# A change to a kernel

A Trainium2 kernel in raw Bass. Each change is traced through the code before it is run; then its result is given, and at the end why.

## The inputs

From the reference program:

~~~python
kernel_name = 'mk_flamingo_gated_d2_seqx_r4_80f387'
~~~

The reference program's inputs, by name, type and shape:

~~~text
x: float32 [8, 112, 512]
ctx_2048: float32 [8, 375, 512]
g_xattn: float32 [2]
g_ffn: float32 [2]
L0_xattn_decay: float32 []
L0_xattn_W_in: float32 [512, 512]
L0_xattn_b_in: float32 [512]
L0_xattn_W_out: float32 [512, 512]
L0_xattn_b_out: float32 [512]
L0_xattn_gamma: float32 [512]
L0_xattn_beta: float32 [512]
L0_ffn_router_w: float32 [32, 512]
L0_ffn_gate_w: float32 [32, 192, 512]
L0_ffn_up_w: float32 [32, 192, 512]
L0_ffn_down_w: float32 [32, 512, 192]
L1_xattn_W_fc: float32 [512, 512]
L1_xattn_b_fc: float32 [512]
L1_xattn_W_q: float32 [512, 512]
L1_xattn_b_q: float32 [512]
L1_xattn_W_k: float32 [512, 512]
L1_xattn_b_k: float32 [512]
L1_xattn_W_v: float32 [512, 512, 1, 1]
L1_xattn_b_v: float32 [512]
L1_ffn_w_router: float32 [2, 512]
L1_ffn_w_fc: float32 [2, 2048, 512]
L1_ffn_w_proj: float32 [2, 512, 2048]
~~~

## The kernel

This version passes the check below. Parts that the changes do not touch are left out, as marked.

~~~python
from contextlib import ExitStack
import numpy as np
import concourse.bass as bass
from concourse import mybir
F32 = mybir.dt.float32
F32R = mybir.dt.float32r
BF16 = mybir.dt.bfloat16
I32 = mybir.dt.int32
U32 = mybir.dt.uint32
ACT = mybir.ActivationFunctionType
ALU = mybir.AluOpType
AX = mybir.AxisListType
B, S, T, D = 8, 112, 375, 512
N = B * S
P = 128
KD = D // P
E0, TOP, I0 = 32, 4, 192
E1, HID = 2, 2048
# ... lines 19 to 25 stand in the diff
SCALE = 1.0 / float(np.sqrt(DG))
NB0 = (N * TOP + E0 * (P - 1)) // P
NB0 += NB0 % 2
NP0 = NB0 // 2
NPL = E0 // 2
NB1 = (N + E1 * (P - 1)) // P
IH = I0 // 2
CH = 256
NCH = HID // CH
HK = CH // P
GU = KD * 2 * I0
RW0 = GU + 2 * D
NR0 = 4
RW1 = E1 * 2 * KD * CH
PIECES = 4
PW = RW1 // PIECES
C_BIN, C_BFC, C_BQ, C_BK, C_GX, C_GF, C_DEC, C_PID = 0, 4, 8, 12, 16, 18, 20, 21
NCOL = 24
FILLS = (NB0 - E0) // 4 * 16
T_LAST, T_DONE = 62, 64
A_X = 0
A_K = A_X + B * D
A_V = A_K + B * KD * T
A_W = A_V + 3 * B * D
A_WFC, A_WQ, A_WK, A_WV = (A_W + i * KD * D for i in range(4))
A_SUP = A_WV + KD * D
A_C = A_SUP + KD * T + 4
A_Z = A_C + 2 * KD * D
# ... lines 54 to 60 stand in the diff
A_REF = A_WK
A_QT = A_C
A_CH = A_W
A_WP = A_K
A_XH = A_WP + 4 * RW1
A_L1 = A_XH + NB1 * D
A_Y1 = A_Z + 4 * D
A_XL = A_Y1 + NB1 * D
def build(nc, x_in, ctx_in, wfc_in, wq_in, wk_in, wv_in, win_in, wout_in, cols_in, gamma_in, beta_in,
          bout_in, bv_in, rw0_in, rw1_in, gu_in, dn_in, ch_in, ident_in, sel_in, iota_in, tri_in, ones_in, out):
    h0_dram = nc.dram_tensor("h0_rows", [N, D], F32, kind="Internal").ap()
    y0_dram = nc.dram_tensor("y0_slots", [NB0 * P, D], F32, kind="Internal").ap()
    h1_dram = nc.dram_tensor("h1_rows", [N, D], F32, kind="Internal").ap()
    y1_dram = nc.dram_tensor("y1_slots", [NB1 * P, D], F32, kind="Internal").ap()
    out_rows = out.rearrange("b s d -> s b d")
    with ExitStack() as ctx:
        def sb(name, shape, dt=F32):
            return ctx.enter_context(nc.sbuf_tensor(name, shape, dt))
        def sem(name):
            return ctx.enter_context(nc.semaphore(name))
        arena_at = -(-nc.sbuf_base // 32) * 32
        arena = sb("arena", [P, A_END])
        assert nc.sbuf_base - arena_at == 4 * A_END, (nc.sbuf_base, arena_at, A_END)
        def at(off, words, parts=P):
            return arena[0:parts, off:off + words]
        def parts_at(name, off, words, dt=F32R):
            return nc.alloc_sbuf_tensor_at(name, [P, words], dt, offset=arena_at + 4 * off)
        w_at = (A_WFC, A_WK, A_WV)
# ... lines 89 to 95 stand in the diff
        c_lo_end = parts_at("ctx_lo_end", A_C + 2 * KD * TE, TE)[:, :]
# ... lines 97 to 103 stand in the diff
        ctx_rows = c_f32[:, :].rearrange("p (b k t) -> p b k t", b=B, k=KD)
        hT = parts_at("turned", A_HT, KD * N, F32)[:, :].rearrange("p (k n) -> p k n", k=KD)
        refT = parts_at("ref", A_REF, KD * N, F32)[:, :].rearrange("p (k n) -> p k n", k=KD)
        decay = parts_at("decay_rows", A_HT, 5 * T, F32)
        ones_row, k_row, r_row, *prod_rows = (decay[:, i * T:(i + 1) * T] for i in range(5))
        x = at(A_X, B * D, S).rearrange("p (b d) -> p b d", b=B)
        ctxk = at(A_K, B * KD * T).rearrange("p (b k t) -> p b k t", b=B, k=KD)
        vals = at(A_V, 3 * B * D, TC).rearrange("p (c d) -> p c d", d=D)
        w_in = at(A_C, KD * D).rearrange("p (k d) -> p k d", k=KD)
        w_out = at(A_C + KD * D, KD * D).rearrange("p (k d) -> p k d", k=KD)
        z = at(A_Z, B * D, S).rearrange("p (b d) -> p b d", b=B)
        gamma = at(A_FREE, D, S)
        beta = at(A_FREE + D, D, S)
        bout = at(A_FREE + 2 * D, D, B)
        sel = at(A_FREE + 3 * D, B * S).rearrange("p (b s) -> p b s", b=B)
        bv = at(A_BV, D, S)
        summ = at(A_HT + 5 * T, D)
        zero_rows = at(A_HT + 5 * T + D, D)
        lg0 = at(A_C + (2 * KD + 1) * TE, B * E0, S).rearrange("p (b e) -> p b e", b=B)
        assert RW0 <= 2 * KD * TE and (2 * KD + 1) * TE + B * E0 <= A_CST - A_C
        z1 = at(A_SUP, D, S)
        hT1 = at(A_SUP + D, KD * S).rearrange("p (k s) -> p k s", k=KD)
        lg1 = at(A_SUP + D + KD * S, B * E1, S).rearrange("p (b e) -> p b e", b=B)
        iota = at(A_CST, P)
        tri = at(A_CST + P, S // 2, S).bitcast(BF16)
        ones_b = at(A_CST + P + S // 2, P // 2, S).bitcast(BF16)
        tile_no = at(A_CST + P + S // 2 + P // 2, B * TOP, S)
# ... lines 131 to 145 left out
        lidx = sb("lidx", [P, NB0 + 2], U32)
        slot_u = sb("slot_u", [S, B * TOP], U32)
        wt = sb("wt", [S, B * TOP])
# ... lines 149 to 155 left out
        names = """ld_kv ld_wfc ld_wk ld_wv ld_ctx1 ld_ctx ld_x ld_sum ld_cst ld_small ld_bv gates_ready u_done kv_mm kv_ev
            ch_ready s1_mm s1_ready sum_mm sum_ready bc_mm y_added beta_ready bv_ready z_ready x_based veps_ready rstd_ready h_ready h_stored
            tr_mm tr_ev lg_mm lg_ev ediff_ready eexp_ready ready_m rank_mm ready_r list_mm list_ready dve_done
            pool_done w_ready x0_landed x1_landed t_mm t_ev u_mm silu_done h_mul h_mm h_ev d_mm y_ev y0_stored y1_stored
# ... lines 160 to 162 left out
            lidx_copied idx_seen zeros_ready bq_ready zero_ready filled summ_zeroed warm pt2_ev ld_wq whi_made wlo_made w_back chi_ready clo_ready sup_ev slo_ready""".split()
# ... lines 164 to 166 left out
        def dispatch_views(E, C, NB):
            pairs = B * C
            off = [A_Z]
            def take(words, parts=S):
                a = off[0]
                off[0] += words
                assert off[0] <= A_FREE
# ... lines 174 to 201 left out
        disp0 = dispatch_views(E0, TOP, NB0)
        disp1 = dispatch_views(E1, 1, NB1)
        assert disp0["cmp_ok"] and disp1["cmp_ok"]
        def pair(off, words, parts=P):
            return [at(off + i * words, words, parts) for i in range(2)]
        xg = pair(A_Z, D)
        xT = [a.rearrange("p (k n) -> p k n", k=KD) for a in pair(A_Z + 2 * D, D)]
        sg = pair(A_Z + 4 * D, I0)
        hm = pair(A_Z + 4 * D + 2 * I0, I0)
        hmT = [a.rearrange("p (k n) -> p k n", k=2) for a in pair(A_Z + 4 * D + 4 * I0, 2 * P, IH)]
        yb = pair(A_Z + 4 * D + 4 * I0 + 4 * P, D)
        g0 = [at(a, D, S) for a in A_G0]
        ring = arena[:, :]
        A_AT = A_Z
# ... lines 216 to 224 left out
        assert A_QB + 4 * KD * S <= A_END
# ... lines 226 to 238 left out
        assert A_L1 + 10 * CH <= A_W and A_XL + NB1 * D <= A_END
# ... lines 240 to 257 left out
        def _(sp):
# ... lines 259 to 272 left out
            load(w_out, wout_in.rearrange("p (k d) -> p k d", k=KD), q.ld_sum)
            load(gamma, gamma_in, q.ld_sum)
            load(beta, beta_in, q.ld_sum)
            load(bout, bout_in, q.ld_sum)
            load(sel, sel_in.rearrange("p (b s) -> p b s", b=B), q.ld_sum)
            load(ident[:], ident_in, q.ld_small)
            load(rw0[:], rw0_in, q.ld_small)
            load(rw1[:], rw1_in, q.ld_small)
            sp.wait_ge(q.zero_ready, 1)
            slots = y0_dram.rearrange("(j p) d -> p j d", p=P)
            zeros4 = zero_rows.rearrange("p (o d) -> p o d", o=1).to_broadcast([P, 4, D])
            for j in range(E0, NB0, 4):
                sp.dma_start(slots[:, j:j + 4], zeros4).then_inc(q.filled, 16)
            sp.wait_ge(q.sum_mm, 1)
            load(iota, iota_in[:, 0:P], q.ld_cst)
            load(tile_no, iota_in[0:S, P:P + B * TOP], q.ld_cst)
            load(tri, tri_in, q.ld_cst)
            load(ones_b, ones_in, q.ld_cst)
            for t in range(B):
                sp.wait_ge(q.h_ready, t + 1)
                sp.dma_start(h0_dram[t * S:(t + 1) * S, :], z[:, t]).then_inc(q.h_stored, 16)
            landed = [q.w0_landed, q.w1_landed, q.w2_landed, q.w3_landed]
            def load_expert(e, slot):
                dst = at(A_RING[slot], GU)
                sp.dma_start(dst, gu_in[bass.ds(e, 1)].rearrange("e p n -> (e p) n")).then_inc(landed[slot], 16)
# ... lines 298 to 312 stand in the diff
            def next_expert(e, slot, rounds):
                ahead = (slot + NR0 - 1) % NR0
                sp.wait_ge(landed[ahead], rounds)
                sp.sem_inc(q.w_ready, 1)
                done = sp.value_load(table[0:1, bass.ds(e + T_DONE, 1)], min_val=2, max_val=NB0 + 1)
                sp.wait_ge(q.d_mm, done)
                load_expert(e + NR0, slot)
            with sp.Fori(0, (E0 - NR0) // NR0) as i:
                for slot in range(NR0):
                    next_expert(i * NR0 + slot, slot, i * 32 + (32 if slot == 0 else 64))
            for e in range((E0 - NR0) // NR0 * NR0, E0 - NR0):
                next_expert(e, e % NR0, 32 * ((e + NR0 - 1) // NR0 + 1))
            sp.wait_ge(landed[(E0 - 1) % NR0], 32 * ((E0 - 1) // NR0 + 1))
            sp.sem_inc(q.w_ready, 1)
            sp.wait_ge(q.d_mm, last_pair(sp) * 2 + 3)
            load(bv, bv_in, q.ld_bv)
            def load_chunk(c):
                for a in range(2):
                    w = RW1 // 2
                    sp.dma_start(w1[:, c % 2 * RW1 + a * w:c % 2 * RW1 + (a + 1) * w], ch_in[c, :, a * w:(a + 1) * w]
                                 ).then_inc((q.c0_landed, q.c1_landed)[c % 2], 16)
            staged = (q.qk0_landed, q.qk1_landed)
            def stage_kv(b, par):
                s = staged[par]
                sp.dma_start(kb[par], ctxk[:, bass.ds(b, 1)].rearrange("p b k t -> p (b k) t")).then_inc(s, 16)
                sp.dma_start(vb[par], vals[:, bass.ds(b * 3, 3)]).then_inc(s, 16)
            def stage_q(b, par):
# ... lines 340 to 364 left out
            for b in range(B - 2, B):
                store_normalized(b)
            for c in range(NCH):
                sp.wait_ge((q.c0_landed, q.c1_landed)[c % 2], 32 * (c // 2 + 1))
                sp.sem_inc(q.ch_ready, 1)
                if c + 2 < NCH:
                    sp.wait_ge(q.wlo_ready, PIECES * (c + 1))
                    load_chunk(c + 2)
            for j in range(NB1):
                sp.wait_ge(q.y1_ev, NB1 * (NCH - 1) + j + 1)
                sp.dma_start(y1_dram[j * P:(j + 1) * P, :], y1[:, j]).then_inc(q.y1_done, 16)
            for t in range(B):
                sp.wait_ge(q.out_ready, t + 1)
                sp.dma_start(out_rows[:, t], x[:, t]).then_inc(q.out_stored, 16)
            sp.wait_ge(q.out_stored, 16 * B)
        @block.gpsimd
        def _(pool):
            pool.memset(zero_rows, 0.0).then_inc(q.zero_ready, 1)
            pool.memset(summ, 0.0).then_inc(q.summ_zeroed, 1)
            pool.memset(mhalf[:], -0.5).then_inc(q.pool_done, 1)
            pool.wait_ge(q.pool_done, 1)
            def root(n):
                pool.wait_ge(q.veps_ready, n + 1)
                pool.tensor_tensor(rstd[:], veps[:], mhalf[:], ALU.pow).then_inc(q.rstd_ready, 1)
            root(0)
# ... lines 390 to 398 stand in the diff
                n = (KD - 1) * T
                pool.tensor_tensor(c_lo_end, c_f32[:, mid:mid + TE], c_hi[:, n:n + TE], ALU.subtract
                                   ).then_inc(q.clo_ready, 1)
                pool.wait_ge(q.clo_ready, SPLIT.index(b) * 2 + 1)
                pool.tensor_tensor(c_lo[:, lo:lo + n + 1], c_f32[:, lo:lo + n + 1], c_hi[:, 0:n + 1], ALU.subtract
                                   ).then_inc(q.clo_ready, 1)
            def sup_rests(b):
                for n in range(KD):
                    pool.wait_ge(q.sup_ev, SPLIT.index(b) * KD + n + 1)
                    pool.wait_ge(q.kv_ev, b * 11 + n + 1)
                    e = slice(n * TE, (n + 1) * TE)
                    pool.tensor_tensor(s_lo[:, e], s_f32[:, e], s_hi[:, e], ALU.subtract).then_inc(q.slo_ready, 1)
            weight_rest(0)
            pool.wait_ge(q.beta_ready, 1)
            for t in range(B):
                pool.tensor_tensor(x[:, t], x[:, t], beta, ALU.add).then_inc(q.x_based, 1)
            weight_rest(1)
            ctx_rest(2)
            root(1)
            sup_rests(2)
            weight_rest(2)
            ctx_rest(3)
            root(2)
# ... lines 422 to 430 stand in the diff
            def gather(par, bufs, rows):
                pool.indirect_dma_start(out=bufs[par], out_offset=None, in_=rows,
                                        in_offset=bass.IndirectOffsetOnAxis(ap=idxb[:, par:par + 1], axis=0)
                                        ).then_inc(landed[par], 16)
            pool.wait_ge(q.list_ready, 1)
            pool.wait_ge(q.h_stored, 16 * B)
            for par in range(2):
                token_column(par, par)
                pool.wait_ge(q.lidx_copied, par + 1)
                gather(par, xg, h0_dram)
            def gather_pair(i):
                for par in range(2):
                    pool.wait_ge(q.t_mm, i * 2 + (par - 1))
                    token_column(i * 2 + par, par)
                    pool.wait_ge(q.lidx_copied, i * 2 + (par + 1))
                    pool.sem_inc(q.idx_seen, 1)
                    gather(par, xg, h0_dram)
            last = last_pair(pool)
            with pool.Fori(1, NPL + 1) as i:
                gather_pair(i)
            further_pairs(pool, last, gather_pair, ahead=1)
            for par in range(2):
                pool.wait_ge(landed[par], last * 16 + 32)
            gath = [q.gath0, q.gath1, q.gath2, q.gath3, q.gath4, q.gath5, q.gath6, q.gath7]
            pool.wait_ge(q.y0_stored, last * 16 + 16)
            pool.wait_ge(q.y1_stored, last * 16 + 16)
            pool.sem_inc(q.idx_seen, 1)
            for n in range(B * TOP):
# ... lines 459 to 465 left out
            for t in range(B):
                pool.tensor_tensor(x[:, t], x[:, t], bv, ALU.add).then_inc(q.x_based, 1)
# ... lines 468 to 479 left out
            assert A_WP + 2 * RW1 <= A_K + (B - 2) * KD * T
# ... lines 481 to 493 left out
            pool.wait_ge(q.list_ready, 2)
# ... lines 495 to 502 left out
            for t in range(B):
                pool.indirect_dma_start(out=g1[t], out_offset=None, in_=y1_dram,
                                        in_offset=bass.IndirectOffsetOnAxis(ap=slot_u[:, t:t + 1], axis=0)
                                        ).then_inc(gath[t], 16)
        @block.scalar
        def _(act):
            act.wait_ge(q.ld_kv, 48)
            act.activation(gates[:, 4:5], cols[:, C_DEC:C_DEC + 1], ACT.Sigmoid).then_inc(q.gates_ready, 1)
            act.activation(gates[:, 0:4], cols[:, C_GX:C_GX + 4], ACT.Tanh).then_inc(q.gates_ready, 1)
            def kv(b, behind={}, split=False):
                bank = [0, 1, 2, 3, 4, 5, 0, 1, 2, 3, 4]
                for n in range(11):
                    act.wait_ge(q.kv_mm, b * 11 + (n + 1))
                    src = ps[:, bank[n], 0:T]
                    if n < KD and split:
                        src, bias = ps[:, bank[n], 0:TE], cols[:, C_BFC + n:C_BFC + n + 1]
                        act.activation(s_f32[:, n * TE:(n + 1) * TE], src, ACT.Relu, bias=bias).then_inc(q.sup_ev, 1)
                        ins = act.activation(s_hi[:, n * TE:(n + 1) * TE], src, ACT.Relu, bias=bias)
                    elif n < KD:
                        ins = act.activation(sup[:, n], src, ACT.Relu, bias=cols[:, C_BFC + n:C_BFC + n + 1])
                    elif n < 2 * KD:
                        m = n - KD
                        if m == 0:
                            act.wait_ge(q.u_done, b * KD + KD)
                        ins = act.activation(ctxk[:, bass.ds(b, 1), m].rearrange("p b t -> p (b t)"), src,
# ... lines 528 to 533 stand in the diff
                    if n in behind:
                        behind[n]()
            def weight_round(i):
                act.activation(w_hi[i], w_f32[i], ACT.Copy).then_inc(q.whi_made, 1)
            def ctx_round(b):
                act.activation(c_hi[:, 0:KD * T + 1], c_f32[:, b * KD * T:(b + 1) * KD * T + 1], ACT.Copy
                               ).then_inc(q.chi_ready, 1)
            def first_ctx_round():
                act.wait_ge(q.sum_mm, 1)
                act.wait_ge(q.ld_ctx, 16 * (B - 2))
                ctx_round(SPLIT[0])
# ... lines 545 to 556 stand in the diff
                act.activation(sg[par], ps[:, 2 + par, 0:I0], ACT.Silu).then_inc(q.silu_done, 1)
            def y_out(j, par, i):
                act.wait_ge(q.d_mm, j + 2)
                if i is not None:
                    act.wait_ge(stored[par], i * 16)
                act.activation(yb[par], ps[:, 6 + par, :], ACT.Copy).then_inc(q.y_ev, 1)
                act.wait_ge(q.y_ev, j + 1)
                act.dma_start(y0_dram[bass.ds(j * P, P), :], yb[par]).then_inc(stored[par], 16)
            act.activation(table_warm[:], gates[:, 0:1], ACT.Silu).then_inc(q.warm, 1)
            act.wait_ge(q.filled, FILLS)
            silu(0, 0)
            silu(1, 1)
            for par in range(2):
                silu(2 + par, par)
                y_out(par, par, None)
            def act_pair(i):
                for par in range(2):
                    silu(i * 2 + par, par)
                    y_out(i * 2 + (par - 2), par, i - 1)
            last = last_pair(act)
            with act.Fori(2, NPL) as i:
                act_pair(i)
            further_pairs(act, last, act_pair)
            for par in range(2):
                y_out(last * 2 + par, par, last)
            with act.Fori(6, B) as b:
                kv(b)
# ... lines 584 to 664 left out
        def _(pe):
            def kv(b, ahead={}):
                bank = [0, 1, 2, 3, 4, 5, 0, 1, 2, 3, 4]
                last = [7, 8, 9, 10, 11, 6]
                first = isinstance(b, int) and b == 0
                for n in range(11):
                    if n in ahead:
                        ahead[n]()
                    if n >= 6:
                        pe.wait_ge(q.kv_ev, b * 11 + (n - 5))
                    elif not first:
                        pe.wait_ge(q.kv_ev, b * 11 + (last[n] - 11))
                    for k in range(KD):
                        if n < KD:
                            o = ps[:, bank[n], 0:T]
                            w = wfc[:, k, n * P:(n + 1) * P]
                            r = ctx_rows[:, b, k]
                        else:
                            if first and k == 0 and n in (KD, 2 * KD):
                                pe.wait_ge(q.ld_wk if n == KD else q.ld_wv, 16)
                            if n == KD:
                                pe.wait_ge(q.kv_ev, b * 11 + (k + 1))
                            if n < 2 * KD:
                                m = n - KD
                                o, w, r = ps[:, bank[n], 0:T], wk[:, k, m * P:(m + 1) * P], sup[:, k]
                            else:
                                c = n - 2 * KD
                                o, w, r = ps[0:TC, bank[n], :], sup[:, k, c * TC:(c + 1) * TC], wv[:, k]
                        ins = pe.matmul(o, w, r, start=(k == 0), stop=(k == KD - 1))
                    ins.then_inc(q.kv_mm, 1)
            def kv_split(b, ahead={}):
                bank = [0, 1, 2, 3, 4, 5, 0, 1, 2, 3, 4]
                at_split = SPLIT.index(b)
# ... lines 698 to 707 left out
                for n in range(KD):
                    step_ahead(n)
                    free(n)
                    for k in range(KD):
# ... lines 712 to 714 left out
                        pe.matmul(o, w(w_hi[0], k, n), hi, start=(k == 0), stop=False)
                        pe.matmul(o, w(w_lo[0], k, n), hi, start=False, stop=False)
                        ins = pe.matmul(o, w(w_hi[0], k, n), lo, start=False, stop=(k == KD - 1))
                    ins.then_inc(q.kv_mm, 1)
                def keys_hi(n):
                    step_ahead(n)
                    free(n)
                    for k in range(KD):
# ... lines 723 to 725 left out
                        pe.matmul(ps[:, bank[n], 0:TE], w(w_hi[1], k, n - KD), hi, start=(k == 0), stop=False)
                        pe.matmul(ps[:, bank[n], 0:TE], w(w_lo[1], k, n - KD), hi, start=False, stop=False)
                def keys_lo(n):
                    for k in range(KD):
                        pe.wait_ge(q.slo_ready, at_split * KD + k + 1)
                        ins = pe.matmul(ps[:, bank[n], 0:TE], w(w_hi[1], k, n - KD), s_lo[:, k * TE:(k + 1) * TE],
                                        start=False, stop=(k == KD - 1))
                    ins.then_inc(q.kv_mm, 1)
# ... lines 734 to 740 left out
                for n in range(2 * KD, 11):
# ... lines 742 to 744 left out
                    for k in range(KD):
                        o = ps[0:TC, bank[n], :]
                        rows = slice(k * TE + c * TC, k * TE + (c + 1) * TC)
                        pe.matmul(o, s_hi[:, rows], w_hi[2][:, k * D:(k + 1) * D], start=(k == 0), stop=False)
                        pe.matmul(o, s_lo[:, rows], w_hi[2][:, k * D:(k + 1) * D], start=False, stop=False)
                        ins = pe.matmul(o, s_hi[:, rows], w_lo[2][:, k * D:(k + 1) * D], start=False,
                                        stop=(k == KD - 1))
                    ins.then_inc(q.kv_mm, 1)
# ... lines 753 to 796 left out
                    ins = pe.matmul(ps[:, 7, 0:E], ones_b, mm[:, t], start=(t == 0), stop=(t == B - 1))
                ins.then_inc(q.rank_mm, 1)
            def token_list(n, v, pairs, NB):
                pe.wait_ge(q.ready_r, n + 1)
                for c in range(pairs):
                    ins = pe.matmul(ps[:, 6, 0:2 * NB], v["rm"][:, c], v["q2"][:, c].rearrange("p a j -> p (a j)"),
                                    start=(c == 0), stop=(c == pairs - 1))
                ins.then_inc(q.list_mm, 1)
            pe.wait_ge(q.ld_kv, 48)
            kv(0, {1: lambda: pe.wait_ge(q.ld_wfc, 16)})
            pe.wait_ge(q.ld_ctx1, 16)
            kv(1, {3: summary_in, 6: summary_out,
                   **{7 + i: lambda i=i: [spread(t) for t in (2 * i, 2 * i + 1)] for i in range(B // 2)}})
            pe.wait_ge(q.ld_ctx, 16 * (B - 2))
            kv_split(2)
            kv_split(3, {t: lambda t=t: (t == 0 and pe.wait_ge(q.ld_small, 48), routed(t)) for t in range(B + 1)})
            kv_split(4, {4: lambda: (pe.wait_ge(q.ld_cst, 64), ranks(0, disp0, E0))})
            landed = (q.x0_landed, q.x1_landed)
            def blk_t(j, par, i):
                pe.wait_ge(landed[par], i * 16 + 16)
                if not isinstance(j, int) or j >= 2:
                    pe.wait_ge(q.t_ev, j - 1)
                for k in range(KD):
                    ins = pe.transpose(ps[:, par, k * P:(k + 1) * P], xg[par][:, k * P:(k + 1) * P], ident[:])
                ins.then_inc(q.t_mm, 1)
# ... lines 822 to 829 stand in the diff
                if not isinstance(j, int) or j >= 2:
                    pe.wait_ge(q.h_mul, j - 1)
                for k in range(KD):
                    ins = pe.matmul(ps[:, 2 + par, 0:2 * I0], xT[par][:, k], ring[:, bass.ds(off + k * 2 * I0, 2 * I0)],
                                    start=(k == 0), stop=(k == KD - 1))
                ins.then_inc(q.u_mm, 1)
            def blk_h(j, par):
                pe.wait_ge(q.h_mul, j + 1)
                if not isinstance(j, int) or j >= 2:
                    pe.wait_ge(q.h_ev, j - 1)
                for k in range(2):
                    ins = pe.transpose(ps[0:IH, 4 + par, k * P:(k + 1) * P], hm[par][:, k * IH:(k + 1) * IH], ident[:])
                ins.then_inc(q.h_mm, 1)
            def blk_d(j, par, off, free=None):
                pe.wait_ge(q.h_ev, j + 1)
                if free is not None:
                    pe.wait_ge(q.y_ev, free)
                elif not isinstance(j, int) or j >= 2:
                    pe.wait_ge(q.y_ev, j - 1)
                for k in range(2):
                    ins = pe.matmul(ps[:, 6 + par, :], hmT[par][:, k], ring[0:IH, bass.ds(off + GU + k * D, D)],
                                    start=(k == 0), stop=(k == 1))
                ins.then_inc(q.d_mm, 1)
            def place(j):
                return pe.value_load(table2[0:1, bass.ds(j, 1)], min_val=min(A_RING), max_val=max(A_RING))
            def step(j, par, i, h=True, d=True):
                e = pe.value_load(table[0:1, bass.ds(j, 1)], min_val=0, max_val=E0 - 1)
                off = place(j)
                pe.wait_ge(q.w_ready, e + 1)
                blk_up(j, par, off)
                if h:
                    blk_h(j - 1, 1 - par)
                blk_t(j + 1, 1 - par, i + par)
                if d:
                    blk_d(j - 2, par, place(j - 2))
            pe.wait_ge(q.list_ready, 1)
            pe.wait_ge(q.kv_ev, 11 * 6)
            step(0, 0, 0, h=False, d=False)
            step(1, 1, 0, d=False)
            step(2, 0, 1)
            step(3, 1, 1)
            last = last_pair(pe)
            def pe_pair(i):
                for par in range(2):
                    step(i * 2 + par, par, i)
            with pe.Fori(2, NPL) as i:
                pe_pair(i)
            further_pairs(pe, last, pe_pair)
            def end_t():
                pe.wait_ge(q.t_ev, last * 2 + 3)
            def end_h():
                blk_h(last * 2 + 1, 1)
            def end_d(par):
                pe.wait_ge(q.silu_done, last * 2 + 2)
                pe.wait_ge(q.h_mul, last * 2 + 2)
# ... lines 885 to 890 stand in the diff
            for t in range(B):
                if t >= 2:
                    pe.wait_ge(q.tr_ev, B + t - 1)
                transposes(1, t)
            pe.wait_ge(q.tr_ev, 2 * B)
            for n in range(16):
                m, half = n % 4, n // 4 % 2
                if n >= 4:
                    pe.wait_ge(q.ref_ev, n - 3)
                if n == 8:
                    pe.wait_ge(q.ld_wq, 16)
                if n == 12:
                    pe.wait_ge(q.ref_ev, 8)
                w, r = (wfc, hT) if n < 8 else (wq, refT)
                for k in range(KD):
                    ins = pe.matmul(ps[:, n % 4, 0:448], w[:, k, m * P:(m + 1) * P], r[:, k, half * 448:half * 448 + 448],
                                    start=(k == 0), stop=(k == KD - 1))
                ins.then_inc(q.ref_mm, 1)
            for t in range(B):
                if t >= 2:
                    pe.wait_ge(q.rt_add, t - 1)
                for k in range(KD):
                    ins = pe.transpose(ps[0:S, 4 + t % 2, k * P:(k + 1) * P], refT[:, k, t * S:(t + 1) * S], ident[:])
                ins.then_inc(q.rt_mm, 1)
            landed_qk = (q.qk0_landed, q.qk1_landed)
# ... lines 916 to 987 left out
            pe.sem_inc(q.o_done, 2)
# ... lines 989 to 1001 left out
            token_list(1, disp1, B, NB1)
            pe.wait_ge(q.list_ready, 2)
            def block_rows(j):
                pe.wait_ge((q.gath0, q.gath1, q.gath2, q.gath3, q.gath4, q.gath5, q.gath6, q.gath7)[j],
                           16 * (B * TOP // 8 + 1))
# ... lines 1007 to 1012 left out
            def products(out, steps, rows, off, width, done):
# ... lines 1014 to 1020 left out
                ins.then_inc(done, 1)
# ... lines 1022 to 1065 left out
        def _(dve):
# ... lines 1067 to 1071 left out
            def layer_stats(rows):
# ... lines 1073 to 1078 left out
                dve.tensor_scalar(veps[:], mv[:, :, 1], EPS, None, ALU.add).then_inc(q.veps_ready, 1)
# ... lines 1080 to 1088 left out
            chain(dve.tensor_tensor_scan(r_row, k_row, ones_row, 0.0, ALU.mult, ALU.add))
            chain(dve.tensor_reduce(gates[:, 5:6], r_row, AX.X, ALU.add))
            dve.tensor_scalar(bq[:], cols[:, C_BQ:C_BQ + KD], SCALE, None, ALU.mult).then_inc(q.bq_ready, 1)
            chain(dve.tensor_scalar(bC[:], cols[:, C_BIN:C_BIN + KD], gates[:, 5:6], None, ALU.mult))
            def decayed(b):
                for k in range(KD):
# ... lines 1095 to 1097 left out
                    dve.tensor_tensor_reduce(prod_rows[n % 2], ctx_rows[:, b, k], r_row, 1.0, 0.0, ALU.mult, ALU.add,
# ... lines 1099 to 1112 left out
            dve.tensor_tensor(s1T[:], ps[:, 6, 0:KD * B].rearrange("p (k b) -> p k b", k=KD),
                              bC[:].rearrange("p (k o) -> p k o", o=1).to_broadcast([P, KD, B]), ALU.add
# ... lines 1115 to 1117 left out
            dve.scalar_tensor_tensor(out=summ[0:B], in0=ps[0:B, 7, :], scalar=1.0 / T, in1=bout, op0=ALU.mult, op1=ALU.add
                                     ).then_inc(q.sum_ready, 1)
            for t in range(B):
                dve.wait_ge(q.bc_mm, t + 1)
                dve.wait_ge(q.z_ready, t + 1)
                dve.tensor_tensor(z[:, t], z[:, t], ps[0:S, 6 + t % 2, :], ALU.add).then_inc(q.y_added, 1)
# ... lines 1124 to 1131 left out
            for t in range(B):
                ins = dve.scalar_tensor_tensor(out=x[:, t], in0=z[:, t], scalar=rstd[:, t:t + 1], in1=x[:, t],
                                               op0=ALU.mult, op1=ALU.add)
# ... lines 1135 to 1150 left out
            def sort(n, v, E, C, NB, meanwhile=None):
# ... lines 1152 to 1154 left out
                chain(dve.tensor_scalar(v["cnti"], ps[:, 7, 0:E], float(P - 1), None, ALU.add))
# ... lines 1156 to 1160 left out
                chain(dve.tensor_tensor_scan(v["cum"], v["ones"], v["nb"], 0.0, ALU.mult, ALU.add))
# ... lines 1162 to 1164 left out
                chain(dve.tensor_tensor(slot, ps[0:S, 6, 0:B * E].rearrange("p (b e) -> p b e", b=B),
                                        v["base"][0:S].rearrange("p (o e) -> p o e", o=1).to_broadcast([S, B, E]),
                                        ALU.add))
# ... lines 1168 to 1171 left out
                chain(dve.tensor_reduce(v["sk"], v["pick"].rearrange("p (c e) -> p c e", e=E), AX.X, ALU.add))
# ... lines 1173 to 1181 left out
                chain(dve.tensor_reduce(v["eb"][0:1], v["cmp"], AX.X, ALU.add))
                chain(dve.tensor_scalar(v["eb"][0:1], v["eb"][0:1], float(E - 1), None, ALU.min))
                chain(dve.tensor_copy(table[0:1, 0:NB], v["eb"][0:1]))
                if n == 0:
                    chain(dve.tensor_scalar(table[0:1, T_DONE:T_DONE + E], v["cum"][0:1], 1.0, None, ALU.add))
# ... lines 1187 to 1191 left out
                    chain(dve.tensor_scalar(t0i, table[0:1, 0:NB], NR0 - 1, None, ALU.bitwise_and))
                    chain(dve.tensor_copy(v["eb"][0:1], t0i))
                    t0 = v["la"][0:1]
                    chain(dve.tensor_scalar(t0, v["eb"][0:1], 0.0, float(A_RING[0]), ALU.is_equal, ALU.mult))
                    for r in range(1, NR0):
                        chain(dve.tensor_scalar(v["slot"][0:1, 0:NB], v["eb"][0:1], float(r), float(A_RING[r]),
                                                ALU.is_equal, ALU.mult))
                        chain(dve.tensor_tensor(t0, t0, v["slot"][0:1, 0:NB], ALU.add))
# ... lines 1200 to 1206 left out
                tn = tile_no.rearrange("p (c o) -> p c o", o=1 if C == TOP else TOP)[:, :, 0:1]
# ... lines 1208 to 1212 left out
                dve.wait_ge(q.list_mm, n + 1)
                chain(dve.tensor_scalar(v["la"], ps[:, 6, 0:NB], float(S), None, ALU.mult))
                dve.tensor_tensor(lidx[:, 0:NB], v["la"], ps[:, 6, NB:2 * NB], ALU.add).then_inc(q.list_ready, 1)
            dve.memset(lidx[:, NB0:NB0 + 2], 0)
            v = disp0
            dve.wait_ge(q.filled, FILLS)
            logits(0, 0, E0, lg0)
            dve.wait_ge(q.h_stored, 16 * B)
            for t in range(B):
                ins = dve.max(v["m8"][:, t], lg0[:, t])
            chain(ins)
            for t in range(B):
                ins = dve.max_index(v["i8"][:, t], v["m8"][:, t], lg0[:, t])
            chain(ins)
            dve.tensor_copy(v["idf"].rearrange("p (b k) -> p b k", b=B), v["i8"][:, :, 0:TOP])
            chain(dve.tensor_copy(v["sk"][:, 0:B].rearrange("p (b o) -> p b o", o=1), v["m8"][:, :, 0:1]))
            dve.tensor_tensor(v["m8"][:, :, 0:TOP], v["m8"][:, :, 0:TOP],
                              v["sk"][:, 0:B].rearrange("p (b o) -> p b o", o=1).to_broadcast([S, B, TOP]),
                              ALU.subtract).then_inc(q.ediff_ready, 1)
            dve.wait_ge(q.ld_cst, 64)
            oh = v["oh"].rearrange("p (c e) -> p c e", e=E0)
            chain(dve.tensor_tensor(oh, iota[0:S, 0:E0].rearrange("p (o e) -> p o e", o=1).to_broadcast([S, B * TOP, E0]),
                                    v["idf"].rearrange("p (c o) -> p c o", o=1).to_broadcast([S, B * TOP, E0]),
                                    ALU.is_equal))
# ... lines 1237 to 1243 stand in the diff
                chain(dve.reciprocal(veps[:], veps[:]))
                chain(dve.tensor_scalar(veps[:], veps[:], gf0, None, ALU.mult))
                chain(dve.tensor_tensor(wt3, wt3, veps[:].rearrange("p (b o) -> p b o", o=1).to_broadcast([S, B, TOP]),
                                        ALU.mult))
            sort(0, v, E0, TOP, NB0, meanwhile=choice_weights)
            def t_ev(j, par):
                dve.wait_ge(q.t_mm, j + 1)
                dve.tensor_copy(xT[par].rearrange("p k n -> p (k n)"), ps[:, par, :]).then_inc(q.t_ev, 1)
            def mul(j, par):
                dve.wait_ge(q.silu_done, j + 1)
                dve.tensor_tensor(hm[par], sg[par], ps[:, 2 + par, I0:2 * I0], ALU.mult).then_inc(q.h_mul, 1)
# ... lines 1255 to 1263 stand in the diff
            def dve_pair(i):
                for par in range(2):
                    j = i * 2 + par
                    h_ev(j - 1, 1 - par)
                    mul(j, par)
                    t_ev(j + 1, 1 - par)
            last = last_pair(dve)
            with dve.Fori(1, NPL) as i:
                dve_pair(i)
            further_pairs(dve, last, dve_pair)
            h_ev(last * 2 + 1, 1)
            gath = [q.gath0, q.gath1, q.gath2, q.gath3, q.gath4, q.gath5, q.gath6, q.gath7]
            for k in range(B * TOP):
                t = k // TOP
                dve.wait_ge(gath[k % 8], 16 * (k // 8 + 1))
                if k % TOP:
                    dve.wait_ge(q.comb_done, k)
                dve.scalar_tensor_tensor(out=x[:, t], in0=g0[k % 8], scalar=wt[:, k:k + 1], in1=x[:, t],
                                         op0=ALU.mult, op1=ALU.add).then_inc(q.comb_done, 1)
            dve.wait_ge(q.comb_done, B * TOP)
            layer_stats(x)
            dve.wait_ge(q.rstd_ready, 4)
            for t in range(B):
                dve.tensor_scalar(z[:, t], x[:, t], mv[:, t, 0:1], rstd[:, t:t + 1], ALU.subtract, ALU.mult
# ... lines 1288 to 1293 left out
            for t in range(B):
                dve.wait_ge(q.rt_mm, t + 1)
                dve.scalar_tensor_tensor(out=x[:, t], in0=ps[0:S, 4 + t % 2, :], scalar=gx1, in1=x[:, t],
                                         op0=ALU.mult, op1=ALU.add).then_inc(q.rt_add, 1)
# ... lines 1298 to 1306 left out
            def out_add(grp, b, m):
# ... lines 1308 to 1311 left out
                for h in range(4):
                    lo = (m // 2 * 4 + h) * DG
                    xs = x[:, bass.ds(b, 1), lo:lo + DG].rearrange("p b d -> p (b d)")
                    ins = dve.scalar_tensor_tensor(out=xs, in0=ps[0:S, 6 + par, P + h * DG:P + (h + 1) * DG],
                                                   scalar=rinv[:, par, h:h + 1], in1=xs, op0=ALU.mult, op1=ALU.add)
# ... lines 1317 to 1321 left out
            def row_var(b):
                dve.wait_ge(q.ln_done, b * 2 + 1)
                dve.sem_inc(q.dve_seen, 1)
                dve.bn_aggr(mv[:, 0], stats[:, 0]).then_inc(q.ln_done, 1)
                dve.wait_ge(q.ln_done, b * 2 + 2)
                dve.tensor_scalar(veps[:, 0:1], mv[:, 0, 1:2], EPS, None, ALU.add).then_inc(q.veps_ready, 1)
# ... lines 1328 to 1374 left out
            chain(dve.tensor_scalar(w1, w1, 1.0, None, ALU.add))
# ... lines 1376 to 1389 left out
            def y_acc(s, j, first):
# ... lines 1391 to 1393 left out
                else:
                    dve.tensor_tensor(y1[:, j], y1[:, j], ps[:, 4 + j % 2, :], ALU.add).then_inc(q.y1_ev, 1)
# ... lines 1396 to 1416 left out
            for t in range(B):
                dve.wait_ge(gath[t], 16 * (B * TOP // 8 + 2))
                dve.scalar_tensor_tensor(out=x[:, t], in0=g1[t], scalar=wt[:, t:t + 1], in1=x[:, t],
                                         op0=ALU.mult, op1=ALU.add).then_inc(q.out_ready, 1)
def kernel(x, ctx_2048, g_xattn, g_ffn, L0_xattn_decay, L0_xattn_W_in, L0_xattn_b_in, L0_xattn_W_out,
# ... lines 1422 to 1444 left out
    gu = gu.transpose(0, 2, 1).reshape(E0, KD, P, 2 * I0).transpose(0, 2, 1, 3).reshape(E0, P, GU)
# ... lines 1446 to 1451 left out
    iota = np.zeros((P, P + B * TOP), np.float32)
    iota[:, :P] = np.arange(P)
    iota[:, P:] = np.repeat(np.arange(B), TOP)
# ... lines 1455 to 1471 left out
~~~

## The check

Each version is built for the chip and then run in the instruction-level simulator with its race detector on. The run must end, and the outputs must be finite and agree with the reference within bounds. A version can fail by a data race, a semaphore race, a deadlock, NaN or inf, wrong values, a read of memory that it has not written, or a refusal by the build. The simulator fills memory that was never written with NaN and refuses most reads of bytes that still belong to an earlier tile.

## Change 1, to the kernel above

~~~diff
--- before.py
+++ after.py
@@ -19,7 +19,7 @@
 H, DG = 16, 32
 TC = T // 3
 TE = T + 1
-SPLIT = (2, 3, 4)
+SPLIT = (2, 3, 4, 5)
 UB = H // 2
 GB = H // 4
 EPS = 1e-5
@@ -54,7 +54,7 @@
 A_HT = A_Z + B * D
 A_FREE = A_HT + KD * N
 A_END = A_FREE + RW0
-A_RING = [A_FREE, A_C, A_Z + 4 * D + 4 * I0 + 4 * P + 2 * D, A_V + 3 * (B - 2) * D]
+A_RING = [A_FREE, A_Z + 4 * D + 4 * I0 + 4 * P + 2 * D, A_C, A_V + 3 * (B - 2) * D]
 A_CST = A_C + 3648
 A_G0 = [a + i * D for a in (A_FREE, A_C) for i in range(4)]
 A_BV = A_FREE + 4 * D
@@ -89,7 +89,7 @@
         w_f32 = [parts_at(f"proj{i}", w_at[i], KD * D, F32)[:, :] for i in range(3)]
         w_lo = [parts_at(f"proj_lo{i}", w_at[i], KD * D)[:, :] for i in range(3)]
         w_hi = [parts_at(f"proj_hi{i}", a, KD * D)[:, :]
-                for i, a in enumerate((A_WQ, A_V + 15 * D, A_V + 15 * D + KD * D))]
+                for i, a in enumerate((A_V + 15 * D, A_WQ, A_V + 15 * D + KD * D))]
         c_f32 = parts_at("ctx_f32", A_K, B * KD * T, F32)
         c_lo = parts_at("ctx_lo", A_K, B * KD * T)
         c_hi = parts_at("ctx_hi", A_C, KD * TE)
@@ -97,7 +97,6 @@
         s_f32 = parts_at("sup_f32", A_SUP, KD * TE, F32)
         s_lo = parts_at("sup_lo", A_SUP, KD * TE)
         s_hi = parts_at("sup_hi", A_C + KD * TE, KD * TE)
-        assert max(SPLIT) < 5
         wfc, wk, wv, wq = (a.rearrange("p (k d) -> p k d", k=KD)
                            for a in (*w_f32, parts_at("proj_q", A_WQ, KD * D, F32)[:, :]))
         sup = s_f32[:, 0:KD * T].rearrange("p (k t) -> p k t", k=KD)
@@ -298,15 +297,14 @@
                 dst = at(A_RING[slot] + GU, 2 * D, IH)
                 sp.dma_start(dst, dn_in[bass.ds(e, 1)].rearrange("e p n -> (e p) n")).then_inc(landed[slot], 16)
             load_expert(0, 0)
-            sp.wait_ge(q.kv_mm, max(SPLIT) * 11 + KD)
-            sp.wait_ge(q.w_back, 1)
+            sp.wait_ge(q.list_ready, 1)
+            load_expert(1, 1)
+            sp.wait_ge(q.w_back, 2)
             load(wq, wq_in.rearrange("p (k d) -> p k d", k=KD), q.ld_wq)
             sp.wait_ge(q.kv_mm, max(SPLIT) * 11 + 11)
-            load_expert(1, 1)
+            load_expert(2, 2)
             sp.wait_ge(q.w_back, 3)
             load_expert(3, 3)
-            sp.wait_ge(q.list_ready, 1)
-            load_expert(2, 2)
             for e in range(NR0 - 1):
                 sp.wait_ge(landed[e], 32)
                 sp.sem_inc(q.w_ready, 1)
@@ -390,9 +388,6 @@
             def weight_rest(i):
                 pool.wait_ge(q.whi_made, i + 1)
                 pool.tensor_tensor(w_lo[i], w_f32[i], w_hi[i], ALU.subtract).then_inc(q.wlo_made, 1)
-            def weight_back(i, done):
-                pool.wait_ge(q.kv_mm, max(SPLIT) * 11 + done)
-                pool.tensor_tensor(w_f32[i], w_lo[i], w_hi[i], ALU.add).then_inc(q.w_back, 1)
             def ctx_rest(b):
                 pool.wait_ge(q.chi_ready, SPLIT.index(b) + 1)
                 lo, mid = b * KD * T, b * KD * T + (KD - 1) * T
@@ -422,9 +417,8 @@
             sup_rests(3)
             ctx_rest(4)
             sup_rests(4)
-            weight_back(0, KD)
-            weight_back(1, 2 * KD)
-            weight_back(2, 11)
+            ctx_rest(5)
+            sup_rests(5)
             landed = (q.x0_landed, q.x1_landed)
             def token_column(j, par):
                 pool.tensor_copy(idxb[:, par:par + 1], lidx[:, bass.ds(j, 1)]).then_inc(q.lidx_copied, 1)
@@ -528,6 +522,8 @@
                                              ACT.Identity, bias=cols[:, C_BK + m:C_BK + m + 1])
                     else:
                         c = n - 2 * KD
+                        if split and b == max(SPLIT) and c == 0:
+                            act.wait_ge(q.w_back, 1)
                         ins = act.activation(vals[:, bass.ds(b * 3 + c, 1)].rearrange("p b t -> p (b t)"),
                                              ps[0:TC, bank[n], :], ACT.Copy, scale=gates[0:TC, 1:2])
                     ins.then_inc(q.kv_ev, 1)
@@ -545,12 +541,12 @@
             kv(0)
             kv(1, {3: lambda: weight_round(0), 7: lambda: weight_round(1), 9: first_ctx_round,
                    10: lambda: weight_round(2)})
-            for b in SPLIT:
-                kv(b, {5: lambda: ctx_round(b + 1)} if b + 1 in SPLIT else {}, split=True)
+            for b in SPLIT[:-1]:
+                kv(b, {5: lambda: ctx_round(b + 1)}, split=True)
             act.wait_ge(q.ediff_ready, 1)
             d = disp0["m8"][:, :, 0:TOP]
             act.activation(wt[:].rearrange("p (b k) -> p b k", b=B), d, ACT.Exp).then_inc(q.eexp_ready, 1)
-            kv(5)
+            kv(SPLIT[-1], split=True)
             stored = (q.y0_stored, q.y1_stored)
             def silu(j, par):
                 act.wait_ge(q.u_mm, j + 1)
@@ -822,8 +818,7 @@
             def first_rows():
                 pe.wait_ge(q.kv_ev, 5 * 11 + 7)
                 blk_t(0, 0, 0)
-            kv(5, {0: lambda: pe.wait_ge(q.w_back, 1), 4: lambda: pe.wait_ge(q.w_back, 2),
-                   8: lambda: (pe.wait_ge(q.w_back, 3), token_list(0, disp0, B * TOP, NB0)), 10: first_rows})
+            kv_split(5, {8: lambda: token_list(0, disp0, B * TOP, NB0), 10: first_rows})
             pe.sem_inc(q.d_mm, 1)
             def blk_up(j, par, off):
                 pe.wait_ge(q.t_ev, j + 1)
@@ -885,6 +880,7 @@
                 blk_d(last * 2 + par, par, place(last * 2 + par), free=last * 2 + par)
             def end_e():
                 pe.wait_ge(q.h_ev, last * 2 + 2)
+            pe.wait_ge(q.w_back, 3)
             kv(6, {0: end_t, 1: end_h, 2: lambda: end_d(0), 3: lambda: end_d(1), 4: end_e})
             kv(7)
             pe.wait_ge(q.kv_ev, 11 * B)
@@ -1237,7 +1233,11 @@
             chain(dve.tensor_reduce(v["slot"].rearrange("p (b e) -> p b e", b=B),
                                     v["oh"].rearrange("p (b k e) -> p b e k", b=B, k=TOP), AX.X, ALU.add))
             dve.tensor_copy(v["m"], v["slot"]).then_inc(q.ready_m, 1)
+            def weight_back(i, done):
+                dve.wait_ge(q.kv_mm, max(SPLIT) * 11 + done)
+                dve.tensor_tensor(w_f32[i], w_lo[i], w_hi[i], ALU.add).then_inc(q.w_back, 1)
             def choice_weights():
+                weight_back(0, KD)
                 dve.wait_ge(q.eexp_ready, 1)
                 wt3 = wt[:].rearrange("p (b k) -> p b k", b=B)
                 chain(dve.tensor_reduce(veps[:], wt3, AX.X, ALU.add))
@@ -1255,9 +1255,11 @@
             def h_ev(j, par):
                 dve.wait_ge(q.h_mm, j + 1)
                 dve.tensor_copy(hmT[par].rearrange("p k n -> p (k n)"), ps[0:IH, 4 + par, 0:2 * P]).then_inc(q.h_ev, 1)
+            weight_back(1, 2 * KD)
             t_ev(0, 0)
             t_ev(1, 1)
             mul(0, 0)
+            weight_back(2, 11)
             h_ev(0, 0)
             mul(1, 1)
             t_ev(2, 0)
~~~

### Trace

1. The diff, hunk by hunk.
 - `SPLIT` gains 5, so batch 5 takes the split path.
 - `A_RING` swaps slots 1 and 2: slot 1 moves to `A_Z + 4352`, slot 2 to `A_C`.
 - `w_hi[0]` moves to `A_V + 15*D` and `w_hi[1]` to `A_WQ`.
 - The assertion `max(SPLIT) < 5` goes.
 - SP's order of loads and waits changes (`list_ready`, `w_back`, `kv_mm`).
 - Pool loses `weight_back` and gains `ctx_rest(5)` and `sup_rests(5)`.
 - ACT waits for `w_back` 1 before the first value write of batch 5, and runs `kv(5, split=True)`.
 - PE runs `kv_split(5)`, and `w_back` 3 is waited for before `kv(6)`.
 - DVE gets `weight_back(0)` in `choice_weights`, `weight_back(1)` before `t_ev(0, 0)`, and `weight_back(2)` after `mul(0, 0)`.

2. Addresses in words. A_K=4096, A_V=16096, A_W=28384, A_WQ=30432, A_WK=32480, A_WV=34528, A_SUP=36576, A_C=38080, A_Z=42176, A_HT=46272, A_FREE=49856, A_END=52416. The total does not change. Ring: slot 0 is 49856..52416, slot 1 is 46528..49088, slot 2 is 38080..40640, slot 3 is 25312..27872. `w_hi[0]` is 23776..25824, `w_hi[1]` is 30432..32480, `w_hi[2]` is 25824..27872.

3. Do the value rows of batch 5 overwrite a weight half still in use? They fill 23776..25312, inside `w_hi[0]` only. ACT waits for `w_back` 1 at c == 0, and `weight_back(0, KD)` first waits for `kv_mm` 59, the count after PE's last support product of batch 5. PE's reads and DVE's read of `w_hi[0]` are both over. Closed by `act.wait_ge(q.w_back, 1)`.

4. Does `wq` land on a live `w_hi[1]`? SP waits for `w_back` 2, which follows `kv_mm` 63, the end of the keys of batch 5. All `w_back` increments come from DVE, whose queue is strict FIFO, so the count identifies the weight.

5. Ring slots. Slot 2 lies over `c_hi` (38080..39584) and part of `s_hi` (39584..41088). Its load follows `kv_mm` 66, the last read of `s_hi` by PE. Slot 3 covers the end of `w_hi[0]` and all of `w_hi[2]`, and its load follows `w_back` 3. Slot 1 lies over `hT`, `summ`, `zero_rows` and possibly the dispatch scratch. `list_ready` 1 is the last instruction of the first sort, after `list_mm`. The printed users of those bytes are finished; the scratch layout is left out. `yb` ends at 42176 + 4352 = 46528, exactly where slot 1 begins.

6. Batch 5 context halves. `ctx_round(5)` runs after item 5 of `kv(4)`, when `kv_mm` is at least 50 and batch 4's support products no longer read `c_hi`. It reads words 7500..9001 of the context. The last one belongs to batch 6 and is loaded, because `ld_ctx` reached 96. `ctx_rest(5)` waits for `chi_ready` 4, and `c_lo_end` at 41088..41464 stays below `lg0` at 41464.

7. Can `weight_back(0)` block the sort? It needs `kv_mm` 59. PE reaches that after `ranks` in `kv_split(4)`, which wants only `ready_m`, printed before the sort. The support items of batch 5 need evictions of batch 4 and `ctx_rest(5)`, not `ready_r`. `token_list` comes at item 8. The exact place of `meanwhile` in `sort` is left out, but no printed line makes 59 depend on it.

8. DVE after the sort. `weight_back(1, 2 * KD)` wants `kv_mm` 63, which PE passes before item 10. `t_ev(0, 0)` wants `t_mm` 1, given by `first_rows` at item 10. That needs `x0_landed` 16: Pool has left `sup_rests(5)`, sees `list_ready` 1 and gathers. So `t_mm` = 1, DVE finishes `t_ev(0, 0)`, and PE finishes batch 5 with `kv_mm` = 66. At this point `w_back` = 2.

9. Next on DVE is `t_ev(1, 1)`, with `dve.wait_ge(q.t_mm, 2)`. Who gives the second `t_mm`? Only `blk_t` increments it, and the next call is in PE's `step(0, 0, 0, h=False, d=False)`. That step runs `pe.wait_ge(q.w_ready, e + 1)`, then `blk_up(j, par, off)`, then `blk_t(j + 1, ...)`. The table value e is at least 0, so PE needs `w_ready` >= 1 before block 1 is transposed.

10. Who raises `w_ready`? The printed increments are SP's. The first stands in `for e in range(NR0 - 1): sp.wait_ge(landed[e], 32); sp.sem_inc(q.w_ready, 1)`. In the new order that loop comes after `sp.wait_ge(q.w_back, 3)` and `load_expert(3, 3)`. SP takes its stream in order: `list_ready` 1 passes, expert 1 is loaded, `w_back` 2 passes, `wq` is loaded, `kv_mm` 66 passes, expert 2 is loaded, and then SP stands at `w_back` 3. Expert 0 may have landed long ago, but `w_ready` remains 0.

11. Who raises `w_back` to 3? Only `weight_back(2, 11)` on DVE, placed after `t_ev(0, 0)`, `t_ev(1, 1)` and `mul(0, 0)`. DVE stands at `t_mm` 2 with the count at 2. Without that wait `mul(0, 0)` would close a second ring: it wants `silu_done` 1, ACT's `silu(0, 0)` wants `u_mm` 1, and `blk_up(0)` also stands behind `w_ready` 1.

12. The cycle is therefore: SP waits for `w_back` 3 from DVE; DVE waits for `t_mm` 2 from PE; PE waits for `w_ready` 1 from SP. Was another path there before? Formerly Pool ran `weight_back(2, 11)` before its gathers, dependent on `kv_mm` only, so SP got 3 without any expert block having run. Moving the call behind `mul(0, 0)` removed that. Routing cannot help, because e + 1 is never below 1.

13. Remaining places. `pe.wait_ge(q.w_back, 3)` before `kv(6)` is never reached. ACT stops at `silu(0, 0)` for `u_mm` 1. Pool's two first gathers finish, then `gather_pair(1)` waits for `t_mm` 1 and 2 and stops too. The float32r outputs of the restored adds have legal SBUF operands, and each pair of inputs starts at partition 0, so the different-quadrant hazard of the Trainium skill's VectorE page does not arise.

14. Weighing. The memory moves appear guarded by `w_back`, `kv_mm` and `list_ready`, and no printed access before the stop is unordered. The three-engine cycle is independent of data and timing, so the forecast is that the run stops just after batch 5, with SP, DVE and PE waiting on each other.

Verdict before the run: it deadlocks (chance of passing: 3 in 100).

### Result

The version deadlocked.

~~~text
DeadlockException: Deadlock detected!
simulate(): machine quiescent with 15 timeline(s) still parked — deadlock:
  Core 0: SP waits for DVE, DVE waits for PE, PE waits for SP.
  The program has branches, so an instruction said to be still to come may never run.
  Core 0: SP is stuck at I-145 (DMACopy, kernel.py:296): w_back (Sem218) is 2 and must be >= 3. DVE I-7588 (TensorTensor, kernel.p
~~~

## Trying a fix

Step 12 holds: SP's I-145 has w_back at 2 and needs 3; DVE's I-7588 is likely weight_back(2, 11), but the message is cut there. That add must precede t_ev(1, 1). Moving SP's loop instead would rely on block 0 using expert 0, 1 or 2.

~~~diff
--- before.py
+++ after.py
@@ -1258,7 +1258,7 @@
             weight_back(1, 2 * KD)
             t_ev(0, 0)
+            weight_back(2, 11)
             t_ev(1, 1)
             mul(0, 0)
-            weight_back(2, 11)
             h_ev(0, 0)
             mul(1, 1)
~~~

The moved add needs only kv_mm 66, which PE gives at the end of kv_split(5) without any w_ready. SP then gets w_back 3, loads expert 3 and raises w_ready, so block 1 is transposed. The operands and counts stay the same. The remaining risk is a race or a wrong value in the new memory layout, including the left-out dispatch scratch, that the deadlock hid. Chance of passing: 83 in 100.

The patched version passed the check.

The pass confirms that nothing before `weight_back(2, 11)` now needs `w_ready`. This cures the fault; the version was not run on a chip. "That add must precede t_ev(1, 1)" is true only while SP's loop stays behind its wait. Given up is the late place of the add: `t_ev(1, 1)` and `mul(0, 0)` now stand behind it. SP's loop of three `w_ready` increments could move ahead of the wait instead, but only if block 0 uses expert 0, 1 or 2; moving the first increment alone would serve only expert 0.

## Why change 1 failed

The deciding rule comes from the code: a wait is met only by increments that do not themselves depend on it. Before the change Pool raised `w_back` ahead of its gathers, from `kv_mm` alone, which protected SP's wait. A chip would hang too (not run); the Trainium skill's page on debugging hangs lists an unsatisfiable set of semaphore waits as a cause.

The trace in hindsight. Steps 9 to 12 decided it. The addresses in step 2 and the counts 59, 63 and 66 recount correctly. Step 13 says "The float32r outputs of the restored adds", but `w_f32` is made with `F32`, so the outputs are float32; `w_lo` and `w_hi`, the inputs, are float32r. The ring in step 11 through `u_mm` is real in the failing version and absent from the patched version. Step 7 leaned on left-out lines of `ranks` and `sort`; the value 2 shows that both earlier restores ran, so that doubt is settled. Step 5 left the dispatch scratch open; the patched version keeps the slots and passed, so the check found no conflict there.

To carry over. When work that feeds a semaphore moves to another engine's queue, list what now precedes it there, and check that none of it needs a signal the waiting engine sends only after that wait.
